# A change to a kernel

A Trainium2 kernel in raw Bass. Each change is traced through the code before it is run; then its result is given, and at the end why.

## The kernel

This version passes the check below. Parts that the changes do not touch are left out, as marked.

~~~python
from contextlib import ExitStack
import numpy as np
import concourse.bass as bass
from concourse import mybir
ALU = mybir.AluOpType
ACT = mybir.ActivationFunctionType
F32 = mybir.dt.float32
I32 = mybir.dt.int32
U32 = mybir.dt.uint32
F32R = mybir.dt.float32r
AX = mybir.AxisListType
P = 128
D = 256
KD = D // P
B = 4
# ... lines 16 to 20 left out
START = 8
def at(eng, sem, done):
    eng.wait_ge(sem, done + START)
# ... lines 24 to 64 left out
def token_stage(nc, K, a):
    L, N, DECAY, INP, TAPS = 4, 64, 0.95, 0.05, 4
    with ExitStack() as ctx:
        sem = lambda n: K["sem"](n)
        sb = lambda n, s, d=F32: ctx.enter_context(nc.sbuf_tensor(n, s, d))
        h, ident, bank = K["h"], K["ident"], K["bank"]
# ... lines 71 to 85 left out
        xT_psum, xT_high, xT_ready = sem("xT_psum"), sem("xT_high"), sem("xT_ready")
        p_psum, p_tap, p_conv1, p_conv2, p_conv, u_ready = sem("p_psum"), sem("p_tap"), sem("p_conv1"), sem("p_conv2"), sem("p_conv"), sem("u_ready")
        g_psum, g_ready = sem("g_psum"), sem("g_ready")
# ... lines 89 to 105 left out
        def _(sp):
            start(sp, g_psum, p_psum, yt_ready, o_psum, x_ready, z_ready, u_ready, hs_ready, yg_ready, xT_ready, p_conv, g_ready,
# ... lines 108 to 131 left out
        def _(pe):
# ... lines 133 to 136 left out
            def step(l, s, n, new, mid, old, last):
# ... lines 138 to 154 left out
                if old:
                    at(pe, yg_ready, MI * (n - 1))
                    if new:
                        at(pe, xT_ready, n + 1)
# ... lines 159 to 168 left out
                if new:
                    at(pe, xT_ready, n + 1)
                    if s == 0:
                        at(pe, w_in_split, l * 2 + 2)
                    for m in range(MI):
# ... lines 174 to 180 left out
                        mm.then_inc(g_psum, 1)
# ... lines 182 to 188 left out
        def _(act):
            def step(l, s, n, new, mid, old, last):
# ... lines 191 to 193 left out
                at(act, g_psum, n * MI - MI)
                for k in range(KD):
                    act.activation(xT[:, s % 2, 0, k, :], bank[PT[k]][:, :], ACT.Copy).then_inc(xT_high, 1)
                if s == 0:
                    act.wait_ge(w_in_loaded, l * 16 + 16)
                    at(act, g_psum, n * MI)
# ... lines 200 to 209 left out
                for m in range(MI):
# ... lines 211 to 216 left out
                    at(act, g_psum, n * MI + m + 1)
# ... lines 218 to 225 left out
        def _(dve):
# ... lines 227 to 236 left out
            def step(l, s, n, new, mid, old, last):
                if new:
# ... lines 239 to 244 left out
                    i.then_inc(xT_ready, 1)
# ... lines 246 to 322 left out
class Norm:
    def __init__(self, ctx, nc, K, name, banks):
# ... lines 325 to 332 left out
        self.xn_ready, self.xT_psum, self.xT_ready = sem("xn_ready"), sem("xT_psum"), sem("xT_ready")
        self.sems = (self.stats, self.var, self.veps, self.rstd_ready, self.xn_ready, self.xT_psum, self.xT_ready)
    def dve_stats(self, dve, b, hb=None):
        hb = b if hb is None else hb
        for t in range(TT):
            i = dve.bn_stats(self.st[:, t, :], self.h[:, hb, t, :])
        i.then_inc(self.stats, 1)
        at(dve, self.stats, b + 1)
        at(dve, self.veps, b)
        dve.memset(self.spare[:, :], 0.0)
        for t in range(TT):
            i = dve.bn_aggr(self.mv[:, t, :], self.st[:, t, :])
        i.then_inc(self.var, 1)
    def pool_rstd(self, pool, b):
        at(pool, self.var, b + 1)
        at(pool, self.rstd_ready, b)
        pool.tensor_tensor(self.ve[:, :], self.mv[:, :, 1], self.K["eps"][:, 0:TT], ALU.add).then_inc(self.veps, 1)
        at(pool, self.veps, b + 1)
        at(pool, self.xn_ready, b)
        pool.tensor_tensor(self.rstd[:, :], self.ve[:, :], self.K["mhalf"][:, 0:TT], ALU.pow).then_inc(self.rstd_ready, 1)
    def dve_apply(self, dve, b, hb=None):
        hb = b if hb is None else hb
        at(dve, self.rstd_ready, b + 1)
        at(dve, self.xT_psum, b)
        for t in range(TT):
            i = dve.tensor_scalar(self.xn[:, t, :], self.h[:, hb, t, :], self.mv[:, t, 0:1], self.rstd[:, t:t + 1],
                                  ALU.subtract, ALU.mult)
        i.then_inc(self.xn_ready, 1)
    def pe_turn(self, pe, b):
        at(pe, self.xn_ready, b + 1)
        for k in range(KD):
            for t in range(TT):
                mm = pe.transpose(self.banks[k][:, t * P:(t + 1) * P], self.xn[:, t, k * P:(k + 1) * P], self.ident[:, :])
        mm.then_inc(self.xT_psum, 1)
    def act_copy(self, act, b):
        at(act, self.xT_psum, b + 1)
        for k in range(KD):
            i = act.activation(self.xT[:, k, :], self.banks[k][:, :], ACT.Copy)
        i.then_inc(self.xT_ready, 1)
def start(eng, *sems):
    for q in sems:
        eng.sem_inc(q, START)
def scan_stage(nc, K, a):
    S, SP2, LIM, SURE = 16, 8, 10000.0, 9000.0
    with ExitStack() as ctx:
        sem = lambda n: K["sem"]("s2_" + n)
        sb = lambda n, s, d=F32: ctx.enter_context(nc.sbuf_tensor("s2_" + n, s, d))
        h, ident, bank = K["h"], K["ident"], K["bank"]
        nm = Norm(ctx, nc, K, "s2n", (bank[4], bank[6]))
# ... lines 382 to 415 left out
        def _(pe):
            pe.wait_ge(loaded, 80)
            pe.wait_ge(w_dt_ready, MI)
            nm.pe_turn(pe, 0)
            with pe.Fori(0, B) as b:
                at(pe, nm.xT_ready, b + 1)
# ... lines 422 to 441 left out
                nm.pe_turn(pe, b + 1)
# ... lines 443 to 468 left out
                at(pe, nm.xT_ready, b + 2)
# ... lines 470 to 491 left out
        def _(act):
# ... lines 493 to 496 left out
            nm.act_copy(act, 0)
            with act.Fori(0, B) as b:
# ... lines 499 to 520 left out
                nm.act_copy(act, b + 1)
# ... lines 522 to 536 left out
        def _(dve):
# ... lines 538 to 547 left out
            nm.dve_stats(dve, 0)
            nm.dve_apply(dve, 0)
            dve.memset(y[:, :, :], 0.0).then_inc(y_zero, 1)
            with dve.Fori(0, B) as b:
                nm.dve_stats(dve, b + 1)
                nm.dve_apply(dve, b + 1)
# ... lines 554 to 625 left out
                    add_y(S - 1)
                with dve.If(sure == 1):
                    states(scan)
                with dve.Else():
                    states(clipped_scan)
                for c in range(MI):
                    at(dve, yT_psum, b * MI + c + 1)
                    dve.scalar_tensor_tensor(y2[:, c, :], xc[:, c, :], par[:, 28 + c:29 + c], bank[c][:, :], ALU.mult, ALU.add).then_inc(y2_ready, 1)
                for c in (1, 3):
                    at(dve, y2_ready, b * MI + c + 1)
                    dve.tensor_tensor(yg[:, c, :], y2[:, c, :], sz[:, c, :], ALU.mult).then_inc(yg_ready, 1)
                at(dve, yT_psum, (b + 1) * MI)
                dve.memset(y[:, :, :], 0.0).then_inc(y_zero, 1)
                for g in range(2):
                    at(dve, o_psum, b * 2 + g + 1)
                    hb = h[:, b, 2 * g:2 * g + 2, :].rearrange("p t d -> p (t d)")
                    dve.tensor_tensor(hb, bank[4 + g][:, :], hb, ALU.add).then_inc(h_ready, 1)
                at(dve, h_ready, (b + 1) * 2)
        @block.gpsimd
        def _(pool):
            nm.pool_rstd(pool, 0)
            with pool.Fori(0, B) as b:
                nm.pool_rstd(pool, b + 1)
                with pool.Fori(0, SP2) as j:
                    at(pool, bc_ready, b + 1)
                    at(pool, dtxT_ready, (b + 1) * TT)
                    for p in range(2):
                        at(pool, dBx_psum, b * (S * MI) + j * (2 * MI) + (p - 1) * MI)
                        for t in (0, 1):
                            pool.tensor_tensor(w[:, p, t, :], dtxT[:, t, :], bc[:, t, :][:, bass.ds(j * 2 + p, 1)].broadcast_to([P, INNER]), ALU.mult).then_inc(w_pool, 1)
                for c in (0, 2):
                    at(pool, y2_ready, b * MI + c + 1)
                    at(pool, o_psum, b * 2)
                    pool.tensor_tensor(yg[:, c, :], y2[:, c, :], sz[:, c, :], ALU.mult).then_inc(yg_ready, 1)
def slot_stage(nc, K, a):
    H, NS, F = 16, 16, 1024
    HS, R, KF = H * NS, B * NS, F // P
    G, GW = 4, 32
    NQ = NS // G
    with ExitStack() as ctx:
        sem = lambda n: K["sem"]("s3_" + n)
        sb = lambda n, s, d=F32: ctx.enter_context(nc.sbuf_tensor("s3_" + n, s, d))
        h, ident, bank = K["h"], K["ident"], K["bank"]
        nm = Norm(ctx, nc, K, "s3n", (bank[0], bank[1]))
        wts = {n: sb(n, [P, KD, D]) for n in ("dWq", "dWkT", "dWv", "dWo", "cWqT", "cWk", "cWv", "cWo")}
        cols = sb("cols", [P, KD, 7])
        e_bias, e_b2 = sb("e_bias", [P, 2 * F]), sb("e_b2", [P, KD, NS])
        slotT, rows = sb("slotT", [P, KD, NS]), sb("rows", [R, 4, D])
        c_bo = sb("c_bo", [P, D])
        W1, Wg, W2 = sb("W1", [P, G, KD, F]), sb("Wg", [P, G, KD, F]), sb("W2", [P, G, KF, D])
        mask = sb("mask", [P, KD, H])
        bqw = sb("bqw", [P, KD, P])
        qh, qblk, md, sbias = sb("qh", [P, KD, NS]), sb("qblk", [P, KD, HS]), sb("md", [P, KD, HS]), sb("sbias", [P, 2])
        mx, top, nb, sm, rs = (sb(n, [P, 2]) for n in ("mx", "top", "nb", "sm", "rs"))
        pr, prT, gT = sb("pr", [P, 2, T]), sb("prT", [P, TT, HS]), sb("gT", [P, KD, HS])
        own, att, attb = sb("own", [P, KD, HS]), sb("att", [P, B, KD, NS]), sb("attb", [P, KD, R])
        o, qbo, st, mv, ve, rstd, on, og, ob = (sb("o", [R, D]), sb("qbo", [R, D]), sb("st", [R, 6]), sb("mv", [R, 2]), sb("ve", [R, 1]),
                                               sb("rstd", [R, 1]), sb("on", [R, D]), sb("og", [R, D]), sb("ob", [R, D]))
        oT, hT, oTb, o2T = (sb(n, [P, KD, NS, B]) for n in ("oT", "hT", "oTb", "o2T"))
        hx = sb("hx", [P, KD, G, GW])
        pre, ug, ugT, yx = sb("pre", [P, 2 * F]), sb("ug", [P, F]), sb("ugT", [P, KF, G * GW]), sb("yx", [P, D])
        kc, vc = sb("kc", [P, KD, B, NS]), sb("vc", [P, KD, B, NS])
        mb, rb, vw = sb("mb", [P, KD, HS]), sb("rb", [P, HS]), sb("vw", [P, 2, D])
        by_tile = lambda x: x.rearrange("p (t s) -> p t s", t=TT)
        cm, cs, cr = sb("cm", [P, TT * H]), sb("cs", [P, TT * H]), sb("cr", [P, TT * H])
        kblk, vblk = gT, own
        sc, cp = by_tile(pr[:, :, :].rearrange("p g t -> p (g t)")), prT
        ce, cd, cpT = by_tile(ug[:, :]), by_tile(ugT[:, :, :].rearrange("p f c -> p (f c)")), pre[:, 0:2 * T].rearrange("p (g t) -> p g t", g=2)
        loaded, bias_loaded, W1_loaded, Wg_loaded, W2_loaded = sem("loaded"), sem("bias_loaded"), sem("W1_loaded"), sem("Wg_loaded"), sem("W2_loaded")
        bias_zero, hx_ready, ugT_psum, ugT_ready, yx_ready, yT_psum = sem("bias_zero"), sem("hx_ready"), sem("ugT_psum"), sem("ugT_ready"), sem("yx_ready"), sem("yT_psum")
        mask1, masked, setup_pe, setup_dve, qblk_ready = sem("mask1"), sem("masked"), sem("setup_pe"), sem("setup_dve"), sem("qblk_ready")
        s_psum, mx_ready, top_ready, nb_ready, pr_exp, rs_ready, pr_ready = (
            sem(n) for n in ("s_psum", "mx_ready", "top_ready", "nb_ready", "pr_exp", "rs_ready", "pr_ready"))
        prT_psum, prT_ready, g_psum, g_ready, v_psum, own_ready, att_ready = (
            sem(n) for n in ("prT_psum", "prT_ready", "g_psum", "g_ready", "v_psum", "own_ready", "att_ready"))
        o_psum, join, jpool, jpe, jact = sem("o_psum"), sem("join"), sem("jpool"), sem("jpe"), sem("jact")
        u_psum, pre_ready, silu_ready, ug_ready, y_psum, o2_ready = (sem(n) for n in ("u_psum", "pre_ready", "silu_ready", "ug_ready", "y_psum", "o2_ready"))
        kv_psum, kv_ready = sem("kv_psum"), sem("kv_ready")
        kblk_ready, mb_psum, mb_ready, rb_psum, rb_ready, vw_psum, vw_ready = (
            sem(n) for n in ("kblk_ready", "mb_psum", "mb_ready", "rb_psum", "rb_ready", "vw_psum", "vw_ready"))
# ... lines 706 to 711 stand in the diff
        by_head = lambda x: x.rearrange("p (h s) -> p h s", h=H)
        over_heads = lambda x: x.rearrange("p (o s) -> p o s", o=1).broadcast_to([P, H, NS])
        @block.sync
        def _(sp):
            start(sp, *nm.sems, s_psum, mx_ready, top_ready, nb_ready, pr_exp, rs_ready, pr_ready, prT_psum, prT_ready, g_psum, g_ready,
                  v_psum, own_ready, att_ready, hx_ready, ugT_psum, ugT_ready, yx_ready, yT_psum, u_psum, pre_ready, silu_ready, ug_ready, y_psum, o2_ready,
                  kblk_ready, mb_psum, mb_ready, rb_psum, rb_ready, vw_psum, vw_ready, sc_psum, sc_ready, cm_ready, cd_ready,
                  ce_ready, cs_ready, cr_ready, cp_ready, cpT_psum, cpT_ready, c_psum, hb_ready, h_ready)
            for n, t in wts.items():
                sp.dma_start(t[:, :, :], a["s3_" + n]).then_inc(loaded, 16)
            for to, src in ((cols[:, :, :], a["s3_cols"]), (e_b2[:, :, :], a["s3_b2"]),
                            (slotT[:, :, :], a["s3_slotT"]), (rows[:, :, :], a["s3_rows"]), (c_bo[:, :], a["s3_cbo"].broadcast_to([P, D]))):
                sp.dma_start(to, src).then_inc(loaded, 16)
            sp.dma_start(mask[:, :, :], a["s3_mask"]).then_inc(loaded, 16)
            sp.wait_ge(bias_zero, 1)
            with sp.Fori(0, NQ) as q:
                at(sp, pre_ready, q * 4)
                for g in range(G):
                    sp.dma_start(e_bias[GW * g:GW * g + B, :], a["s3_bias"][bass.ds(q * G + g, 1), :].broadcast_to([B, 2 * F])).then_inc(bias_loaded, 16)
                for w, name, done, used in ((W1, "s3_W1", W1_loaded, q * 4), (Wg, "s3_Wg", Wg_loaded, q * 4)):
                    at(sp, u_psum, used - (2 if w is W1 else 0))
                    for g in range(G):
                        sp.dma_start(w[:, g, :, :], a[name][q * G + g]).then_inc(done, 16)
                at(sp, y_psum, q)
                for g in range(G):
                    sp.dma_start(W2[:, g, :, :], a["s3_W2"][q * G + g]).then_inc(W2_loaded, 16)
        @block.tensor
        def _(pe):
            pe.wait_ge(loaded, NLOAD)
            for m in range(KD):
                for k in range(KD):
                    mm = pe.matmul(bank[2][:, m * NS:(m + 1) * NS], wts["dWq"][:, k, m * P:(m + 1) * P], slotT[:, k, :], start=(k == 0), stop=(k == KD - 1))
            mm.then_inc(setup_pe, 1)
            pe.wait_ge(qblk_ready, KD)
            for m in range(KD):
                for k in range(KD):
                    mm = pe.matmul(bank[3][:, m * HS:(m + 1) * HS], wts["dWkT"][:, k, m * P:(m + 1) * P], qblk[:, k, :], start=(k == 0), stop=(k == KD - 1))
            for g in range(2):
                for k in range(KD):
# ... lines 751 to 758 stand in the diff
                    for k in range(KD):
                        mm = pe.matmul(bank[2 + g][:, :], md[:, k, g * P:(g + 1) * P], nm.xT[:, k, :], start=(k == 0), stop=(k == KD - 1))
                    mm.then_inc(s_psum, 1)
                at(pe, pr_ready, (b + 1) * 2)
                for q in range(2):
                    for t in range(2):
                        for g in range(2):
                            mm = pe.transpose(bank[4 + q][:, t * HS + g * P:t * HS + (g + 1) * P], pr[:, g, (2 * q + t) * P:(2 * q + t + 1) * P], ident[:, :])
                    mm.then_inc(prT_psum, 1)
                at(pe, prT_ready, (b + 1) * 2)
                for m in range(KD):
                    for t in range(TT):
                        mm = pe.matmul(bank[6][:, m * HS:(m + 1) * HS], nm.xn[:, t, m * P:(m + 1) * P], prT[:, t, :], start=(t == 0), stop=(t == TT - 1))
                mm.then_inc(g_psum, 1)
                at(pe, g_ready, b + 1)
                at(pe, own_ready, b * KD)
                for m in range(KD):
# ... lines 776 to 782 stand in the diff
            pe.wait_ge(join, KD + 2)
            for k in range(KD):
                mm = pe.transpose(bank[1][:, k * R:(k + 1) * R], o[:, k * P:(k + 1) * P], ident[0:R, 0:R])
            mm.then_inc(jpe, 1)
            pe.wait_ge(jpool, 4)
            for k in range(KD):
                mm = pe.transpose(bank[2][:, k * R:(k + 1) * R], ob[:, k * P:(k + 1) * P], ident[0:R, 0:R])
            mm.then_inc(jpe, 1)
            with pe.Fori(0, NQ) as q:
                at(pe, hx_ready, q + 1)
                for j, (w, there) in enumerate(((W1, W1_loaded), (Wg, Wg_loaded))):
                    pe.wait_ge(there, (q + 1) * (16 * G))
                    for c in range(2):
                        at(pe, pre_ready, q * 4 + (2 * j + c + 1) - 4)
                        for k in range(KD):
                            for g in range(G):
                                mm = pe.matmul(bank[2 * j + c][GW * g:GW * (g + 1), :], hx[:, k, g, :], w[:, g, k, c * 512:(c + 1) * 512],
                                               start=(k == 0), stop=(k == KD - 1))
                        mm.then_inc(u_psum, 1)
                at(pe, ug_ready, q + 1)
                for f in range(KF):
                    mm = pe.transpose(bank[4 + f // 4][:, (f % 4) * P:(f % 4 + 1) * P], ug[:, f * P:(f + 1) * P], ident[:, :])
                mm.then_inc(ugT_psum, 1)
                at(pe, ugT_ready, q * 2 + 2)
                pe.wait_ge(W2_loaded, (q + 1) * (16 * G))
                for f in range(KF):
                    for g in range(G):
                        mm = pe.matmul(bank[6][GW * g:GW * (g + 1), 0:D], ugT[:, f, GW * g:GW * (g + 1)], W2[:, g, f, :], start=(f == 0), stop=(f == KF - 1))
                mm.then_inc(y_psum, 1)
                at(pe, yx_ready, q + 1)
                for k in range(KD):
                    mm = pe.transpose(bank[7][:, k * P:(k + 1) * P], yx[:, k * P:(k + 1) * P], ident[:, :])
                mm.then_inc(yT_psum, 1)
            pe.wait_ge(o2_ready, NQ * KD + START)
            for j, w in enumerate(("cWk", "cWv")):
                for m in range(KD):
# ... lines 819 to 826 stand in the diff
                    for k in range(KD):
                        mm = pe.matmul(bank[2][:, m * HS:(m + 1) * HS], wts["cWqT"][:, k, m * P:(m + 1) * P], kblk[:, k, :], start=(k == 0), stop=(k == KD - 1))
                mm.then_inc(mb_psum, 1)
                for k in range(KD):
                    mm = pe.matmul(bank[3][:, 0:HS], bqw[:, k, :], kblk[:, k, :], start=(k == 0), stop=(k == KD - 1))
                mm.then_inc(rb_psum, 1)
                for g in range(2):
# ... lines 834 to 840 stand in the diff
                        for k in range(KD):
                            mm = pe.matmul(bank[5 + q][:, t * HS:(t + 1) * HS], nm.xT[:, k, (2 * q + t) * P:(2 * q + t + 1) * P], mb[:, k, :], start=(k == 0), stop=(k == KD - 1))
                    mm.then_inc(sc_psum, 1)
                at(pe, cp_ready, b + 1)
                for g in range(2):
                    for t in range(TT):
                        mm = pe.transpose(bank[g][:, t * P:(t + 1) * P], cp[:, t, g * P:(g + 1) * P], ident[:, :])
                    mm.then_inc(cpT_psum, 1)
                at(pe, cpT_ready, b * 2 + 2)
                at(pe, vw_ready, b + 1)
                for q, bk in ((0, 2), (1, 7)):
                    for t in range(2):
# ... lines 853 to 862 stand in the diff
                    at(act, prT_psum, b * 2)
                    act.activation(pr[:, g, :], bank[2 + g][:, :], ACT.Exp, bias=nb[:, g:g + 1], accum_out=sm[:, g:g + 1]).then_inc(pr_exp, 1)
                for q in range(2):
                    at(act, prT_psum, b * 2 + q + 1)
                    at(act, g_psum, b)
                    act.activation(prT[:, 2 * q:2 * q + 2, :], bank[4 + q][:, :], ACT.Copy).then_inc(prT_ready, 1)
# ... lines 869 to 874 stand in the diff
            act.wait_ge(jpe, 3)
            for k in range(KD):
                act.activation(hT[:, k, :, :], bank[2][:, k * R:(k + 1) * R].rearrange("p (b s) -> p s b", b=B), ACT.Copy).then_inc(jact, 1)
            with act.Fori(0, NQ) as q:
                at(act, pre_ready, q * 4 + 4)
                act.activation(pre[:, :], pre[:, :], ACT.Silu).then_inc(silu_ready, 1)
# ... lines 881 to 888 stand in the diff
                at(act, rb_psum, b + 1)
                at(act, sc_ready, b * 2)
                act.activation(rb[:, :], bank[3][:, 0:HS], ACT.Copy).then_inc(rb_ready, 1)
                at(act, vw_psum, b + 1)
                at(act, c_psum, b * 2)
                act.activation(vw[:, :, :], bank[4][:, :], ACT.Copy).then_inc(vw_ready, 1)
                at(act, cd_ready, b + 1)
                at(act, cp_ready, b)
                act.activation(ce[:, :, :], cd[:, :, :], ACT.Exp).then_inc(ce_ready, 1)
                for g in range(2):
# ... lines 899 to 904 stand in the diff
            dve.memset(hx[:, :, :, :], 0.0).then_inc(bias_zero, 1)
            dve.wait_ge(bias_zero, 2)
            dve.wait_ge(loaded, NLOAD)
            dve.wait_ge(setup_pe, 1)
            for m in range(KD):
                dve.tensor_scalar(qh[:, m, :], bank[2][:, m * NS:(m + 1) * NS], cols[:, m, 0:1], 0.25, ALU.add, ALU.mult).then_inc(setup_dve, 1)
            dve.wait_ge(setup_dve, 2)
            for m in range(KD):
                dve.tensor_tensor(by_head(qblk[:, m, :]), headmask(m), over_heads(qh[:, m, :]), ALU.mult).then_inc(qblk_ready, 1)
            for k in range(KD):
                dve.tensor_scalar(bqw[:, k, :], K["ones"][:, :], cols[:, k, 3:4], None, ALU.mult)
            dve.wait_ge(setup_pe, 2)
# ... lines 917 to 926 stand in the diff
                    dve.tensor_reduce(mx[:, g:g + 1], bank[2 + g][:, :], AX.X, ALU.max).then_inc(mx_ready, 1)
                    at(dve, mx_ready, b * 2 + g + 1)
                    dve.tensor_scalar(top[:, g:g + 1], mx[:, g:g + 1], sbias[:, g:g + 1], -1.0, ALU.add, ALU.mult).then_inc(top_ready, 1)
# ... lines 930 to 940 stand in the diff
                at(dve, own_ready, b * KD + KD)
                for m in range(KD):
                    dve.tensor_reduce(att[:, b, m, :], own[:, m, :].rearrange("p (h s) -> p s h", h=H), AX.X, ALU.add).then_inc(att_ready, 1)
            dve.wait_ge(att_ready, B * KD + START)
            for m in range(KD):
                dve.tensor_scalar(attb[:, m, :].rearrange("p (b s) -> p b s", b=B), att[:, :, m, :], cols[:, m, 2:3], None, ALU.add).then_inc(join, 1)
            dve.tensor_tensor(qbo[:, :], rows[:, 0, :], rows[:, 1, :], ALU.add).then_inc(join, 1)
            dve.wait_ge(join, KD + 1)
            dve.wait_ge(jpe, 1)
            dve.tensor_tensor(o[:, :], bank[0][0:R, 0:D], qbo[:, :], ALU.add).then_inc(join, 1)
            dve.wait_ge(join, KD + 2)
            dve.bn_stats(st[:, :], o[:, :]).then_inc(join, 1)
            dve.wait_ge(join, KD + 3)
            dve.bn_aggr(mv[:, :], st[:, :]).then_inc(join, 1)
            dve.wait_ge(jpool, 2)
            dve.wait_ge(join, KD + 4)
            dve.tensor_scalar(on[:, :], o[:, :], mv[:, 0:1], rstd[:, :], ALU.subtract, ALU.mult).then_inc(join, 1)
            dve.wait_ge(jact, KD)
            for k in range(KD):
                dve.tensor_tensor(oTb[:, k, :, :], oT[:, k, :, :], e_b2[:, k, :].rearrange("p (s o) -> p s o", o=1).broadcast_to([P, NS, B]), ALU.add).then_inc(jact, 1)
            dve.wait_ge(jact, 3 * KD)
            with dve.Fori(0, NQ) as q:
                at(dve, u_psum, q * 4)
                dve.tensor_copy(hx[:, :, :, 0:B], hT[:, :, bass.ds(q * G, G), :]).then_inc(hx_ready, 1)
                dve.wait_ge(bias_loaded, (q + 1) * (16 * G))
                at(dve, ug_ready, q)
                for c in range(4):
                    at(dve, u_psum, q * 4 + c + 1)
                    dve.tensor_tensor(pre[:, c * 512:(c + 1) * 512], bank[c][:, :], e_bias[:, c * 512:(c + 1) * 512], ALU.add).then_inc(pre_ready, 1)
                at(dve, silu_ready, q + 1)
                at(dve, ugT_psum, q)
                dve.tensor_tensor(ug[:, :], pre[:, 0:F], pre[:, F:2 * F], ALU.mult).then_inc(ug_ready, 1)
                at(dve, y_psum, q + 1)
                at(dve, yT_psum, q)
                dve.tensor_copy(yx[:, :], bank[6][:, 0:D]).then_inc(yx_ready, 1)
                at(dve, yT_psum, q + 1)
# ... lines 977 to 982 stand in the diff
            for m in range(KD):
                dve.wait_ge(kv_psum, 2)
# ... lines 985 to 992 stand in the diff
                        dve.tensor_tensor(by_head(to[:, m, :]), headmask(m), src[:, m, bass.ds(b, 1), :].broadcast_to([P, H, NS]), ALU.mult).then_inc(kblk_ready, 1)
                at(dve, rb_ready, b + 1)
                for q in range(2):
                    at(dve, sc_psum, b * 2 + q + 1)
                    dve.tensor_tensor(sc[:, 2 * q:2 * q + 2, :], bank[5 + q][:, :].rearrange("p (t s) -> p t s", t=2),
                                      rb[:, :].rearrange("p (o s) -> p o s", o=1).broadcast_to([P, 2, HS]), ALU.add).then_inc(sc_ready, 1)
                flat = lambda x: x.rearrange("p t (h s) -> p (t h) s", h=H)
                wide = lambda x: x.rearrange("p (t o) -> p t o", o=1).broadcast_to([P, TT * H, NS])
                at(dve, sc_ready, b * 2 + 2)
                dve.tensor_reduce(cm[:, :], flat(sc[:, :, :]), AX.X, ALU.max).then_inc(cm_ready, 1)
# ... lines 1003 to 1008 stand in the diff
                dve.reciprocal(cr[:, :], cs[:, :]).then_inc(cr_ready, 1)
# ... lines 1010 to 1015 stand in the diff
                    hb = h[:, b, 2 * q:2 * q + 2, :].rearrange("p t d -> p (t d)")
# ... lines 1017 to 1024 stand in the diff
            pool.tensor_tensor(rstd[:, :], ve[:, :], K["mhalf"][0:R, 0:1], ALU.pow).then_inc(jpool, 1)
            pool.wait_ge(join, KD + 5)
# ... lines 1027 to 1036 stand in the diff
        sem = lambda n: K["sem"]("s4_" + n)
        sb = lambda n, s, d=F32: ctx.enter_context(nc.sbuf_tensor("s4_" + n, s, d))
        h, ident, bank = K["h"], K["ident"], K["bank"]
        nm = Norm(ctx, nc, K, "s4n", (bank[0], bank[1]))
        w_in, w_cv, w_fc, w_cp, w_out = (sb("w_in", [P, KD, 2 * INNER]), sb("w_cv", [P, MI, TAPS, P]), sb("w_fc", [P, MI, D]),
                                         sb("w_cp", [P, KD, INNER]), sb("w_out", [P, MI, D]))
        par = sb("par", [P, 4 * MI + KD])
        hc, sg, r = sb("hc", [P, MI, H1]), sb("sg", [P, MI, T]), sb("r", [P, MI, T])
        st, mv, ve, rstd, spare = sb("st", [P, TT, 6]), sb("mv", [P, TT, 2]), sb("ve", [P, TT]), sb("rstd", [P, TT]), sb("spare", [P, 1])
        rn, rnT, f, r2 = sb("rn", [P, TT, INNER]), sb("rnT", [P, MI, T]), sb("f", [P, KD, T]), sb("r2", [P, MI, T])
        loaded, zeroed = sem("loaded"), sem("zeroed")
        p_psum, hc_ready, g_psum, sg_ready, cv_psum, r_ready = (sem(n) for n in ("p_psum", "hc_ready", "g_psum", "sg_ready", "cv_psum", "r_ready"))
        rT_psum, stats, var, veps, rstd_ready, rn_ready = (sem(n) for n in ("rT_psum", "stats", "var", "veps", "rstd_ready", "rn_ready"))
        rnT_psum, rnT_ready, f_psum, f_ready, cp_psum, r2_ready, o_psum, h_ready = (
            sem(n) for n in ("rnT_psum", "rnT_ready", "f_psum", "f_ready", "cp_psum", "r2_ready", "o_psum", "h_ready"))
        block = ctx.enter_context(nc.Block())
        @block.sync
        def _(sp):
            start(sp, *nm.sems, p_psum, hc_ready, g_psum, sg_ready, cv_psum, r_ready, rT_psum, stats, var, veps, rstd_ready, rn_ready,
                  rnT_psum, rnT_ready, f_psum, f_ready, cp_psum, r2_ready, o_psum, h_ready)
            for to, src in ((w_in[:, :, :], a["s4_in"]), (par[:, :], a["s4_par"]), (w_fc[:, :, :], a["s4_fc"]),
                            (w_cp[:, :, :], a["s4_cp"]), (w_out[:, :, :], a["s4_out"])):
                sp.dma_start(to, src).then_inc(loaded, 16)
            sp.wait_ge(zeroed, 1)
            for g in range(2):
                q = slice(64 * g, 64 * g + 64)
                sp.dma_start(w_cv[q, :, :, q], a["s4_cv"][q]).then_inc(loaded, 16)
        @block.tensor
        def _(pe):
            pe.wait_ge(loaded, 16 * 7)
            pe.wait_ge(zeroed, 2)
            def project(b):
                at(pe, nm.xT_ready, b + 1)
                for m in range(MI):
                    at(pe, hc_ready, b * MI + m - 1)
                    for k in range(KD):
                        mm = pe.matmul(bank[5 + m % 2][:, :], w_in[:, k, m * P:(m + 1) * P], nm.xT[:, k, :], start=(k == 0), stop=(k == KD - 1))
                    mm.then_inc(p_psum, 1)
                    at(pe, sg_ready, b * MI + m)
                    for k in range(KD):
                        mm = pe.matmul(bank[4][:, :], w_in[:, k, INNER + m * P:INNER + (m + 1) * P], nm.xT[:, k, :], start=(k == 0), stop=(k == KD - 1))
                    mm.then_inc(g_psum, 1)
            nm.pe_turn(pe, 0)
            project(0)
            with pe.Fori(0, B) as b:
                for m in range(MI):
                    at(pe, r_ready, b * MI + m - 1)
                    if m == 0:
                        at(pe, hc_ready, b * MI + MI)
                        at(pe, h_ready, b * 2)
                    for j in range(TAPS):
                        mm = pe.matmul(bank[5 + m % 2][:, :], w_cv[:, m, j, :], hc[:, m, j:j + T], start=(j == 0), stop=(j == TAPS - 1))
                    mm.then_inc(cv_psum, 1)
                at(pe, f_ready, b * KD)
                nm.pe_turn(pe, b + 1)
                at(pe, r_ready, b * MI + MI)
                at(pe, nm.xT_ready, b + 2)
                at(pe, r2_ready, b * MI)
                for t in range(TT):
                    for c in range(MI):
                        mm = pe.transpose(bank[t][:, c * P:(c + 1) * P], r[:, c, t * P:(t + 1) * P], ident[:, :])
                    mm.then_inc(rT_psum, 1)
                project(b + 1)
                at(pe, rn_ready, b * TT + TT)
                at(pe, hc_ready, (b + 2) * MI)
                at(pe, sg_ready, (b + 2) * MI)
                for c in range(MI):
                    for t in range(TT):
                        mm = pe.transpose(bank[4 + c][:, t * P:(t + 1) * P], rn[:, t, c * P:(c + 1) * P], ident[:, :])
                    mm.then_inc(rnT_psum, 1)
                at(pe, rnT_ready, b * MI + MI)
                for m in range(KD):
                    for k in range(MI):
                        mm = pe.matmul(bank[m][:, :], w_fc[:, k, m * P:(m + 1) * P], rnT[:, k, :], start=(k == 0), stop=(k == MI - 1))
                    mm.then_inc(f_psum, 1)
                at(pe, f_ready, b * KD + KD)
                for m in range(MI):
                    at(pe, r2_ready, b * MI + m - 1)
                    for k in range(KD):
                        mm = pe.matmul(bank[2 + m % 2][:, :], w_cp[:, k, m * P:(m + 1) * P], f[:, k, :], start=(k == 0), stop=(k == KD - 1))
# ... lines 1117 to 1124 left out
        def _(act):
            act.wait_ge(loaded, 16 * 7)
            def projected(b):
                for m in range(MI):
# ... lines 1129 to 1131 left out
                    at(act, g_psum, b * MI + m + 1)
                    at(act, r_ready, b * MI)
                    act.activation(sg[:, m, :], bank[4][:, :], ACT.Silu).then_inc(sg_ready, 1)
            nm.act_copy(act, 0)
            projected(0)
            with act.Fori(0, B) as b:
                nm.act_copy(act, b + 1)
# ... lines 1139 to 1148 left out
        def _(dve):
# ... lines 1150 to 1152 left out
            nm.dve_stats(dve, 0)
            nm.dve_apply(dve, 0)
            with dve.Fori(0, B) as b:
                for m in range(MI):
                    if m == 0:
                        nm.dve_stats(dve, b + 1)
                    if m == 1:
                        nm.dve_apply(dve, b + 1)
# ... lines 1161 to 1186 left out
        def _(pool):
            nm.pool_rstd(pool, 0)
            with pool.Fori(0, B) as b:
                nm.pool_rstd(pool, b + 1)
# ... lines 1191 to 1196 left out
def expert_stage(nc, K, a, out):
# ... lines 1198 to 1204 left out
    with ExitStack() as ctx:
        sem = lambda n: K["sem"]("s5_" + n)
        sb = lambda n, s, d=F32: ctx.enter_context(nc.sbuf_tensor("s5_" + n, s, d))
        h, ident, bank = K["h"], K["ident"], K["bank"]
        X = nc.dram_tensor("expert_inputs", (NT * P, D), F32, kind="Internal").ap()
        Y = nc.dram_tensor("expert_outputs", (NT * P, D), F32, kind="Internal").ap()
        with ExitStack() as first:
# ... lines 1212 to 1229 left out
            with nc.Block() as block:
# ... lines 1231 to 1243 left out
                def _(pe):
                    pe.wait_ge(loaded, 64)
                    nm.pe_turn(pe, 0)
                    with pe.Fori(0, B) as b:
                        at(pe, nm.xT_ready, b + 1)
# ... lines 1249 to 1253 left out
                        nm.pe_turn(pe, b + 1)
# ... lines 1255 to 1258 left out
                def _(act):
                    nm.act_copy(act, 0)
                    with act.Fori(0, B) as b:
                        nm.act_copy(act, b + 1)
# ... lines 1263 to 1265 left out
                def _(dve):
                    dve.memset(zeros[:, :], 0.0).then_inc(zero_set, 1)
                    dve.wait_ge(loaded, 64)
                    nm.dve_stats(dve, 0)
                    nm.dve_apply(dve, 0)
                    with dve.Fori(0, B) as b:
                        nm.dve_stats(dve, b + 1)
                        at(dve, xall_ready, b + 1)
                        nm.dve_apply(dve, b + 1)
                        at(dve, l_psum, b + 1)
                        dve.tensor_copy(lg[:, bass.ds(b * TT, TT), :].rearrange("p t e -> p (t e)"), bank[2][:, 0:TT * E]).then_inc(l_ready, 1)
                    dve.wait_ge(l_ready, B + START)
# ... lines 1278 to 1329 left out
                def _(pool):
                    nm.pool_rstd(pool, 0)
                    with pool.Fori(0, B) as b:
                        nm.pool_rstd(pool, b + 1)
                        at(pool, nm.xn_ready, b + 1)
# ... lines 1335 to 1337 left out
                    pool.wait_ge(xall_ready, B + START)
# ... lines 1339 to 1515 left out
             "bank": [ctx.enter_context(nc.psum_tensor(f"bank{i}", [P, 512], F32)) for i in range(8)]}
# ... lines 1517 to 1592 left out
~~~

## The check

Each version is built for the chip and then run in the instruction-level simulator with its race detector on. The run must end, and the outputs must be finite and agree with the reference within bounds. A version can fail by a data race, a semaphore race, a deadlock, NaN or inf, wrong values, a read of memory that it has not written, or a refusal by the build. The simulator fills memory that was never written with NaN and refuses most reads of bytes that still belong to an earlier tile.

## Change 1, to the kernel above

~~~diff
--- before.py
+++ after.py
@@ -706,6 +706,7 @@
         sc_psum, sc_ready, cm_ready, cd_ready, ce_ready, cs_ready, cr_ready, cp_ready = (
             sem(n) for n in ("sc_psum", "sc_ready", "cm_ready", "cd_ready", "ce_ready", "cs_ready", "cr_ready", "cp_ready"))
         cpT_psum, cpT_ready, c_psum, hb_ready, h_ready = (sem(n) for n in ("cpT_psum", "cpT_ready", "c_psum", "hb_ready", "h_ready"))
+        AGAIN = B + 1
         NLOAD = 16 * (len(wts) + 6)
         block = ctx.enter_context(nc.Block())
         headmask = lambda k: mask[:, k, :].rearrange("p (h o) -> p h o", o=1).broadcast_to([P, H, NS])
@@ -751,8 +752,8 @@
                     mm = pe.matmul(bank[4][:, g:g + 1], qblk[:, k, g * P:(g + 1) * P], cols[:, k, 1:2], start=(k == 0), stop=(k == KD - 1))
             mm.then_inc(setup_pe, 1)
             pe.wait_ge(setup_dve, 3)
+            nm.pe_turn(pe, 0)
             with pe.Fori(0, B) as b:
-                nm.pe_turn(pe, b)
                 at(pe, nm.xT_ready, b + 1)
                 for g in range(2):
                     at(pe, pr_exp, b * 2 + g)
@@ -776,7 +777,9 @@
                     for k in range(KD):
                         mm = pe.matmul(bank[7][:, m * HS:(m + 1) * HS], wts["dWv"][:, k, m * P:(m + 1) * P], gT[:, k, :], start=(k == 0), stop=(k == KD - 1))
                 mm.then_inc(v_psum, 1)
+                nm.pe_turn(pe, b + 1)
             pe.wait_ge(join, KD)
+            pe.wait_ge(nm.xT_ready, AGAIN + START)
             for k in range(KD):
                 mm = pe.matmul(bank[0][0:R, 0:D], attb[:, k, :], wts["dWo"][:, k, :], start=(k == 0), stop=(k == KD - 1))
             mm.then_inc(jpe, 1)
@@ -819,8 +822,8 @@
                     for k in range(KD):
                         mm = pe.matmul(bank[6 + j][:, m * R:(m + 1) * R], wts[w][:, k, m * P:(m + 1) * P], o2T[:, k, :, :].rearrange("p s b -> p (s b)"), start=(k == 0), stop=(k == KD - 1))
                 mm.then_inc(kv_psum, 1)
+            nm.pe_turn(pe, AGAIN)
             with pe.Fori(0, B) as b:
-                nm.pe_turn(pe, b + B)
                 at(pe, kblk_ready, b * (2 * KD) + 2 * KD)
                 at(pe, h_ready, b * 2)
                 for m in range(KD):
@@ -834,7 +837,7 @@
                     for k in range(KD):
                         mm = pe.matmul(bank[4][:, g * D:(g + 1) * D], vblk[:, k, g * P:(g + 1) * P], wts["cWo"][:, k, :], start=(k == 0), stop=(k == KD - 1))
                 mm.then_inc(vw_psum, 1)
-                at(pe, nm.xT_ready, b + (B + 1))
+                at(pe, nm.xT_ready, b + (AGAIN + 1))
                 at(pe, mb_ready, b + 1)
                 for q in range(2):
                     for t in range(2):
@@ -853,10 +856,11 @@
                         for g in range(2):
                             mm = pe.matmul(bank[bk][:, t * D:(t + 1) * D], cpT[:, g, (2 * q + t) * P:(2 * q + t + 1) * P], vw[:, g, :], start=(g == 0), stop=(g == 1))
                     mm.then_inc(c_psum, 1)
+                nm.pe_turn(pe, b + (AGAIN + 1))
         @block.scalar
         def _(act):
+            nm.act_copy(act, 0)
             with act.Fori(0, B) as b:
-                nm.act_copy(act, b)
                 for g in range(2):
                     at(act, nb_ready, b * 2 + g + 1)
                     at(act, s_psum, b * 2 + g + 1)
@@ -869,6 +873,7 @@
                 at(act, g_psum, b + 1)
                 at(act, v_psum, b)
                 act.activation(gT[:, :, :], bank[6][:, :], ACT.Copy).then_inc(g_ready, 1)
+                nm.act_copy(act, b + 1)
             act.wait_ge(jpe, 2)
             for k in range(KD):
                 act.activation(oT[:, k, :, :], bank[1][:, k * R:(k + 1) * R].rearrange("p (b s) -> p s b", b=B), ACT.Copy).then_inc(jact, 1)
@@ -881,8 +886,8 @@
                 for c in range(2):
                     at(act, ugT_psum, q + 1)
                     act.activation(ugT[:, 4 * c:4 * c + 4, :], bank[4 + c][:, :], ACT.Copy).then_inc(ugT_ready, 1)
+            nm.act_copy(act, AGAIN)
             with act.Fori(0, B) as b:
-                nm.act_copy(act, b + B)
                 at(act, mb_psum, b + 1)
                 at(act, sc_psum, b * 2)
                 act.activation(mb[:, :, :], bank[2][:, :], ACT.Copy).then_inc(mb_ready, 1)
@@ -899,6 +904,7 @@
                     at(act, cpT_psum, b * 2 + g + 1)
                     at(act, c_psum, b * 2)
                     act.activation(cpT[:, g, :], bank[g][:, :], ACT.Copy).then_inc(cpT_ready, 1)
+                nm.act_copy(act, b + (AGAIN + 1))
         @block.vector
         def _(dve):
             dve.memset(e_bias[:, :], 0.0).then_inc(bias_zero, 1)
@@ -917,10 +923,9 @@
             dve.tensor_copy(sbias[:, :], bank[4][:, 0:2])
             dve.tensor_copy(md[:, :, :].rearrange("p k s -> p (k s)"), bank[3][:, :]).then_inc(setup_dve, 1)
             dve.wait_ge(setup_dve, 3)
+            nm.dve_stats(dve, 0)
+            nm.dve_apply(dve, 0)
             with dve.Fori(0, B) as b:
-                nm.dve_stats(dve, b)
-                at(dve, g_psum, b)
-                nm.dve_apply(dve, b)
                 for g in range(2):
                     at(dve, s_psum, b * 2 + g + 1)
                     at(dve, nb_ready, b * 2 + g)
@@ -930,11 +935,14 @@
                     at(dve, top_ready, b * 2 + g + 1)
                     at(dve, pr_exp, b * 2)
                     dve.tensor_scalar(nb[:, g:g + 1], top[:, g:g + 1], sbias[:, g:g + 1], None, ALU.add).then_inc(nb_ready, 1)
+                nm.dve_stats(dve, b + 1)
                 for g in range(2):
                     at(dve, pr_exp, b * 2 + g + 1)
                     dve.reciprocal(rs[:, g:g + 1], sm[:, g:g + 1]).then_inc(rs_ready, 1)
                     at(dve, rs_ready, b * 2 + g + 1)
                     dve.tensor_scalar(pr[:, g, :], pr[:, g, :], rs[:, g:g + 1], None, ALU.mult).then_inc(pr_ready, 1)
+                at(dve, g_psum, b + 1)
+                nm.dve_apply(dve, b + 1)
                 at(dve, v_psum, b + 1)
                 for m in range(KD):
                     dve.tensor_tensor(by_head(own[:, m, :]), by_head(bank[7][:, m * HS:(m + 1) * HS]), headmask(m), ALU.mult).then_inc(own_ready, 1)
@@ -977,6 +985,8 @@
                 for k in range(KD):
                     dve.tensor_tensor(o2T[:, k, bass.ds(q * G, G), :], bank[7][:, k * P:(k + 1) * P].rearrange("p (g c) -> p g c", g=G)[:, :, 0:B],
                                       oTb[:, k, bass.ds(q * G, G), :], ALU.add).then_inc(o2_ready, 1)
+            nm.dve_stats(dve, AGAIN, 0)
+            nm.dve_apply(dve, AGAIN, 0)
             for m in range(KD):
                 dve.wait_ge(kv_psum, 1)
                 dve.tensor_scalar(kc[:, m, :, :], bank[6][:, m * R:(m + 1) * R].rearrange("p (s b) -> p b s", b=B), cols[:, m, 4:5], 0.25, ALU.add, ALU.mult).then_inc(kv_ready, 1)
@@ -985,8 +995,6 @@
                 dve.tensor_scalar(vc[:, m, :, :], bank[7][:, m * R:(m + 1) * R].rearrange("p (s b) -> p b s", b=B), cols[:, m, 5:6], None, ALU.add).then_inc(kv_ready, 1)
             dve.wait_ge(kv_ready, 2 * KD)
             with dve.Fori(0, B) as b:
-                nm.dve_stats(dve, b + B, b)
-                nm.dve_apply(dve, b + B, b)
                 at(dve, vw_psum, b)
                 for src, to in ((kc, kblk), (vc, vblk)):
                     for m in range(KD):
@@ -1003,6 +1011,7 @@
                 at(dve, cm_ready, b + 1)
                 at(dve, ce_ready, b)
                 dve.tensor_tensor(flat(cd[:, :, :]), flat(sc[:, :, :]), wide(cm[:, :]), ALU.subtract).then_inc(cd_ready, 1)
+                nm.dve_stats(dve, b + (AGAIN + 1), b + 1)
                 at(dve, ce_ready, b + 1)
                 dve.tensor_reduce(cs[:, :], flat(ce[:, :, :]), AX.X, ALU.add).then_inc(cs_ready, 1)
                 at(dve, cs_ready, b + 1)
@@ -1010,6 +1019,7 @@
                 at(dve, cr_ready, b + 1)
                 at(dve, cpT_psum, b * 2)
                 dve.tensor_tensor(flat(cp[:, :, :]), flat(ce[:, :, :]), wide(cr[:, :]), ALU.mult).then_inc(cp_ready, 1)
+                nm.dve_apply(dve, b + (AGAIN + 1), b + 1)
                 at(dve, hb_ready, b + 1)
                 for q, bk in ((0, 2), (1, 7)):
                     at(dve, c_psum, b * 2 + q + 1)
@@ -1017,8 +1027,9 @@
                     dve.tensor_tensor(hb, bank[bk][:, :], hb, ALU.add).then_inc(h_ready, 1)
         @block.gpsimd
         def _(pool):
+            nm.pool_rstd(pool, 0)
             with pool.Fori(0, B) as b:
-                nm.pool_rstd(pool, b)
+                nm.pool_rstd(pool, b + 1)
             pool.wait_ge(join, KD + 4)
             pool.tensor_tensor(ve[:, :], mv[:, 1:2], K["eps"][0:R, 0:1], ALU.add).then_inc(jpool, 1)
             pool.wait_ge(jpool, 1)
@@ -1027,10 +1038,11 @@
             pool.tensor_tensor(og[:, :], on[:, :], rows[:, 2, :], ALU.mult).then_inc(jpool, 1)
             pool.wait_ge(jpool, 3)
             pool.tensor_tensor(ob[:, :], og[:, :], rows[:, 3, :], ALU.add).then_inc(jpool, 1)
+            nm.pool_rstd(pool, AGAIN)
             with pool.Fori(0, B) as b:
-                nm.pool_rstd(pool, b + B)
-                at(pool, nm.xn_ready, b + (B + 1))
+                at(pool, nm.xn_ready, b + (AGAIN + 1))
                 pool.tensor_tensor(h[:, b, :, :], h[:, b, :, :], c_bo[:, :].rearrange("p (o d) -> p o d", o=1).broadcast_to([P, TT, D]), ALU.add).then_inc(hb_ready, 1)
+                nm.pool_rstd(pool, b + (AGAIN + 1))
 def conv_stage(nc, K, a):
     TAPS, H1 = 4, T + 3
     with ExitStack() as ctx:
~~~

### Trace

**Step 1. The hunks, in order.**
- New constant `AGAIN = B + 1` = 5.
- PE loop 1: `pe_turn(0)` before the loop. `pe_turn(b)` leaves the top and `pe_turn(b + 1)` stands after the `v_psum` matmuls (banks 0, 1, `nm.xn`, `xT_psum`).
- After it: a new wait `xT_ready >= AGAIN + START`.
- PE loop 2: `pe_turn(AGAIN)` before, `pe_turn(b + AGAIN + 1)` at the end. The score wait becomes `b + (AGAIN + 1)`.
- ACT: `act_copy` moves the same way in both loops.
- DVE loop 1: stats and apply of 0 go before the loop. Stats(b+1) follows the `nb` writes, and apply(b+1) follows the `pr` scaling behind `g_psum, b + 1`.
- DVE loop 2: stats/apply(AGAIN, 0) before the `kv_psum` waits. Stats(b+AGAIN+1, b+1) follows `cd`, apply follows `cp`.
- Pool: `pool_rstd` is shifted alike. The `h` bias add waits on `xn_ready` at `b + (AGAIN + 1)`.

**Step 2. Do the turn numbers agree on all four engines?** Loop 1 has turns 0, then 1 to 4: five turns. Each nm semaphore ends at 8 + 5 = 13. Loop 2 has turn 5, then b+6 = 6, 7, 8, 9. DVE, Pool, PE and ACT each list exactly these. Loop 2 scores at b=0 wait for `xT_ready` 6+8, which turn 5 gives; at b=3 for 9+8, turn 8. Turn 5+b holds `h` slot b, so the data fit. Turn 4 and turn 9 are surplus and nothing reads their result.

**Step 3. Do turns 4 and 9 read `h[:, 4]` out of bounds or unwritten?** The allocation is left out. The passing `scan_stage` runs `nm.dve_stats(dve, b + 1)` for b up to 3 with the same `self.h[:, hb, t, :]`, so slot 4 is already read there by the same instruction after the token stage. The printed stages 2 and 3 write only `h[:, b, ...]` with b < 4, so that slot is as it was.

**Step 4. `nm.xn` in loop 1.** The matmuls into bank 6 read `nm.xn[:, t, ...]` as well as the transposes. Can apply(b+1) overwrite it too early? At b=0 DVE waits for `g_psum` 1+8, incremented by the last of those matmuls, and apply waits `xT_psum` 1+8. At b=3 it waits for 4+8. The removed wait was `g_psum, b` ahead of apply(b), the same relation. The read side is covered since `pe_turn(b)` waited for `xn_ready` b+1. Turn 5 rewrites `xn` after `xT_psum` 5+8, the transposes of turn 4, which follow every bank 6 read.

**Step 5. `nm.xT`.** ACT copy(b+1) writes it while score matmuls of b could still read. The copy waits for `xT_psum` b+2, incremented by transposes issued after those matmuls. The Trainium skill's tensor engine page says MATMULs start and complete in program order, so the reads have ended. Loop 2 has the same order: scores, then `pe_turn`, then the copy.

**Step 6. Banks 0 and 1.** Turn b+1 in loop 1 overwrites banks that ACT copied in turn b; PE passed `xT_ready, b + 1` in the same trip. After loop 1, bank 0 takes the `attb` matmul. Is the copy of turn 4 done? The added `pe.wait_ge(nm.xT_ready, 13)` asks for all five copies, and the fifth makes 13. Bank 1 comes later on PE and is covered too.
Turn 5 meets banks 0 and 1 last read by the DVE `pre` adds. PE has passed `ug_ready` and `o2_ready` for all NQ trips, after those adds.
In loop 2, `cp` transposes also use banks 0 and 1. They come after PE's `xT_ready, b + 6` wait, hence after the copy of turn b+5. Turn b+6 follows `cpT_ready, b * 2 + 2`, so ACT has read both `cpT` halves. No bank is read and written at once.

**Step 7. Statistics buffers.** Stats(b+1) overwrites `mv`. Pool's read of the variance ended: `veps` b+1 is waited for. DVE's apply(b) reads come earlier on DVE, a strict FIFO queue, and PE in loop 1 gives `s_psum` for b only after turn b's `xn_ready`, which DVE waited for. In loop 2 stats(b+6) is behind `sc_psum`, which needs turn b+5's `xT_ready`. For `rstd`, Pool waits `xn_ready` of its own index before rewriting; for `ve`, `rstd_ready`. Apply gets `mv` through `var`, Pool, `rstd_ready`.

**Step 8. `h` in loop 2.** Pool adds `c_bo` to `h[:, b]` after `xn_ready` b+6, that is after turn b+5, whose stats and apply read slot b. Could turn b+6 read a slot already biased? It reads slot b+1, and Pool touches that only after `xn_ready` b+7. Pool on slot b and DVE on slot b+1 may overlap in time, but the bytes differ. DVE's own add into slot b is behind `hb_ready, b + 1`.

**Step 9. Deadlock, loop 1, b=0.** DVE stats(1) needs `veps` 1, given by Pool's turn 0. Pool rstd(1) needs `var` 2 and `xn_ready` 1, both available. DVE's `g_psum` 1 needs `pr_ready` 2 (already issued on DVE) and `prT_ready` 2 from ACT, whose `g_psum, b` wait is 0. PE then needs `g_ready` from ACT, whose `v_psum, b` is 0, and gives `v_psum`. PE waits `xn_ready` 2, from apply(1), which precedes DVE's `v_psum` wait. ACT copy(1) follows. For b=3 the same order holds; Pool leaves after turn 4 and waits for `join`, which DVE reaches.

**Step 10. Deadlock between and in loop 2.** Pool's turn 5 comes after `ob`, needing `var` 6. DVE reaches stats(5) after the NQ loop, which needs from Pool `jpool` 4 only, already past. Apply(5) stands before `kv_psum`, and waits on nothing PE holds back: `xT_psum` 5 is old. PE's turn 5 comes after the kv matmuls.
At b=0 Pool needs `xn_ready` 6, adds, then needs `var` 7 from stats(6), which DVE issues after `cd`. Apply(6) needs `rstd_ready` 7, from Pool. PE gives `c_psum` before waiting for `xn_ready` 7, and DVE issues apply(6) before waiting for `c_psum`. ACT copy(6) is its last step of the trip. At b=3 turn 9 closes the same way.

**Step 11. Waits lost from the loop tops.** PE bank 2/3 reuse in loop 1 is held by `pr_exp`, bank 4/5 by `prT_ready`, bank 7 by `own_ready`. In loop 2 bank 2 and 7 are held by `h_ready, b * 2`, banks 3, 5 and 6 through `sc_ready` and `cp_ready`, bank 4 through `vw_ready`. `kblk` and `vblk` are held by `vw_psum, b`, and at b=0 their aliases `gT` and `own` ended with loop 1. None leaned on the removed turn.

**Step 12. Weighing.** No step yields a fault. The riskiest new access is the DVE rewrite of `nm.xn` inside loop 1, closed by `at(dve, g_psum, b + 1)`; next is the bank 0 write after the loop, closed by the wait on `AGAIN + START`. What stays unseen is the size of `h`, which the scan stage already exercises. The forecast is that the version passes.

Verdict before the run: it passes the check (chance of passing: 91 in 100).

### Result

The version passed the check.

## Why change 1 passed

A near version failed with a data race:

~~~text
PsumBankConflict: PSUM bank conflict (core 0): PE WRITE(bank0) and the earlier Activation READ(bank0) both use PSUM bank 0, partitions 0-31, and nothing orders them: the earlier instruction is Activation instruction #768 and engine PE is only synchronized with Activation instructions through #767.
Prior Instruction I-5114 : ACT Activation wait:S[s3n_xT_psum]>=R[Activation_tmp_5111] out=[dt.float32@s3n_xT_set:[[1024, 128], [1, 512]]] in=[dt.float32@bank0_set:[[512, 128], [1, 512]], 0, 1, 0] func=ActivationFunctionType.Copy 
[cut]
~~~

From that version to this one:

~~~diff
--- before.py
+++ after.py
@@ -780,4 +780,5 @@
                 nm.pe_turn(pe, b + 1)
             pe.wait_ge(join, KD)
+            pe.wait_ge(nm.xT_ready, AGAIN + START)
             for k in range(KD):
                 mm = pe.matmul(bank[0][0:R, 0:D], attb[:, k, :], wts["dWo"][:, k, :], start=(k == 0), stop=(k == KD - 1))
~~~

The change adds a fifth turn to the first loop. The last trip (b = 3) ends with `nm.pe_turn(pe, b + 1)`, which transposes into banks 0 and 1, and ACT empties them in `nm.act_copy(act, b + 1)`. Right after the loop, PE writes `bank[0][0:R, 0:D]` for the `attb` product.

Before the change, PE waited `at(pe, nm.xT_ready, b + 1)` after its last turn, inside the loop. With the turns shifted, that wait at b = 3 asks for 4 + 8 = 12 and covers turns 0 to 3 only. `pe.wait_ge(join, KD)` follows DVE's `att` and `attb` work and says nothing of ACT's fifth copy.

The added `pe.wait_ge(nm.xT_ready, AGAIN + START)` asks for 5 + 8 = 13, which only the fifth copy supplies.

The near version lacks this one line. Its message names an `Activation READ(bank0)`, waiting on `s3n_xT_psum`, and PE synchronized only through #767 while the read is #768. The PE instruction is cut; likely it is the `attb` matmul.

The message states the deciding rule: nothing orders a PE write and an ACT read of one bank and partitions. The Trainium skill's PSUM page makes the same pair, when simultaneous, a `PSUM_COLLISION` on the chip.

The trace in hindsight. The forecast was right. Step 6 decided it: it asked whether turn 4's copy was done before the `attb` matmul into bank 0, and closed that with the wait for 13. The recount agrees: START 8 plus five copies. Step 3 rested on a left-out line, the allocation of `h`, and argued from `scan_stage`, which reads the same slot 4. The pass settles for the simulator that turns 4 and 9 read neither out of bounds nor unwritten bytes, and that the orders of steps 4 to 8 and the cross-engine waits of steps 9 and 10 hold.

To carry over. When a loop body is software-pipelined so that its last trip runs a surplus stage, check the first code after the loop that reuses that stage's PSUM banks: where the in-loop wait covers one turn fewer than have been issued, that code must be ordered after the reader of the surplus turn, as PE's wait for 13 does here.
